# A change to a kernel

A Trainium2 kernel in raw Bass. Each change is traced through the code before it is run; then its result is given, and at the end why.

## The inputs

From the reference program:

~~~python
kernel_name = 'mk_sandwich_d1_jaxref_r2_a8ec8b'
~~~

The reference program's inputs, by name, type and shape:

~~~text
L0_attn_x: float32 [8, 2048, 512]
L0_attn_Wq: float32 [512, 512]
L0_attn_bq: float32 [512]
L0_attn_Wk: float32 [512, 512]
L0_attn_bk: float32 [512]
L0_attn_Wv: float32 [512, 512]
L0_attn_bv: float32 [512]
L0_attn_Wo: float32 [512, 512]
L0_attn_bo: float32 [512]
L0_ffn_attn_mask: bool [2048, 2048]
L0_ffn_Wg: float32 [512, 16]
L0_ffn_Wq: float32 [16, 512, 64]
L0_ffn_bq: float32 [16, 64]
L0_ffn_Wkv: float32 [16, 512, 128]
L0_ffn_bkv: float32 [16, 128]
L0_ffn_Wo: float32 [16, 64, 512]
L0_ffn_bo: float32 [512]
L0_ffn_ln_g: float32 [512]
L0_ffn_ln_b: float32 [512]
~~~

## The kernel

This version passes the check below. Parts that the changes do not touch are left out, as marked.

~~~python
from contextlib import ExitStack
import concourse.bass as bass
from concourse import mybir
F32 = mybir.dt.float32
F32R = mybir.dt.float32r
ALU = mybir.AluOpType
ACT = mybir.ActivationFunctionType
AX = mybir.AxisListType
P = 128
B, S, E = 8, 2048, 512
H = 16
D = E // H
EC = E // P
NT = B * S // P
NV = NT // 2
EPS = 1e-5
SCALE = 1.0 / float(D) ** 0.5
OFF = -float(2 ** 100)
DMA = 16
def fused(nc, xa, xt, xr, wq, wk, wv, wo, wq0, wk0, wv0, bq, bk, bv, bo, ln_g, ln_b, v_d, x_d, out):
    with ExitStack() as ctx:
        def sb(name, shape, dt=F32):
            return ctx.enter_context(nc.sbuf_tensor(name, shape, dt))
        def sem(name):
            return ctx.enter_context(nc.semaphore(name))
        def bank(name):
            return ctx.enter_context(nc.psum_tensor(name, [P, E], F32))
# ... lines 28 to 30 left out
        wo_hi, wo_lo = sb("wo_hi", [P, EC, E], F32R), sb("wo_lo", [P, EC, E], F32R)
# ... lines 32 to 35 left out
        own = sb("own", [P, 2])
        g_row = sb("g_row", [P, E])
        b_row = sb("b_row", [P, E])
# ... lines 39 to 44 left out
        xT_hi = [sb(f"xT_hi{i}", [P, EC, P], F32R) for i in range(2)]
        xT_lo = [sb(f"xT_lo{i}", [P, EC, P], F32R) for i in range(2)]
        q_sb = sb("q_sb", [P, E])
        kT = [sb(f"kT{i}", [P, 32, H]) for i in range(2)]
        qT = [sb(f"qT{i}", [P, 32, H]) for i in range(2)]
        k_bd = sb("k_bd", [P, 2, 2, E])
        p_bd = sb("p_bd", [P, 2, 2, E])
        v_tok = [sb(f"v_tok{i}", [P, E]) for i in range(2)]
# ... lines 53 to 66 stand in the diff
        ve = {k: sb(f"ve{k}", [P, 2]) for k in "XABC"}
        rs = {k: sb(f"rs{k}", [P, 2, 2]) for k in "ABC"}
# ... lines 69 to 76 left out
        ps_v, ps_k, ps_q, ps_y = bank("ps_v"), bank("ps_k"), bank("ps_q"), bank("ps_y")
        ps_s = ctx.enter_context(nc.psum_tensor("ps_s", [P, 2, E], F32))
        ps_o = ctx.enter_context(nc.psum_tensor("ps_o", [P, 2, E], F32))
# ... lines 80 to 89 left out
        b_loaded = sem("b_loaded")
        consts = sem("consts")
        own_done = sem("own_done")
        y_done = sem("y_done")
        x_first = sem("x_first")
        x_loaded = [sem(f"x_loaded{i}") for i in range(2)]
        r_loaded = [sem(f"r_loaded{i}") for i in range(2)]
        stats_done = {k: sem(f"stats_done{k}") for k in "XABC"}
# ... lines 98 to 117 left out
        s_ready = sem("s_ready")
        o_ready = sem("o_ready")
# ... lines 120 to 122 left out
        vtok_done = sem("vtok_done")
# ... lines 124 to 128 left out
        sub_done = sem("sub_done")
        exp_done = sem("exp_done")
        total_done = sem("total_done")
# ... lines 132 to 134 left out
        ohi_done = sem("ohi_done")
        olo_done = sem("olo_done")
        lny_done = sem("lny_done")
        x1_done = sem("x1_done")
        lnx_done = sem("lnx_done")
        zg_done = sem("zg_done")
        z_done = sem("z_done")
        lnz_done = sem("lnz_done")
# ... lines 143 to 153 left out
        end_g = [sem(f"end_g{i}") for i in range(4)]
        end_z = [sem(f"end_z{i}") for i in range(4)]
        end_out = [sem(f"end_out{i}") for i in range(4)]
# ... lines 157 to 163 stand in the diff
        END = NT - 4
# ... lines 165 to 177 stand in the diff
        @block.sync
        def _(sp):
            def load_x(v):
                sp.dma_start(x_in[v % 2][:, :, :], xa[v]).then_inc(x_loaded[v % 2], DMA)
            def load_xt(v):
                sp.dma_start(x_t[v % 2][:, :, :, :], xt[v]).then_inc(xt_loaded[v % 2], DMA)
            def load_r(v):
                sp.dma_start(res[:, v % 2, :, :], xr[v]).then_inc(r_loaded[v % 2], DMA)
            def load_half(k, w, i):
                sp.dma_start(raw[k][:, halves[i], :], w[:, halves[i], :]).then_inc(w_loaded[k][i], DMA)
            def rows_store(v):
                sp.wait_ge(root_done["X"], v + 1)
                if v >= 4:
                    sp.wait_ge(mr_loaded[v % 2], DMA * (v // 2 - 1))
                sp.dma_start(x_d[v % 2], mr[v % 3][:, 0:2, :].rearrange("p k j -> p (k j)")).then_inc(mr_stored[v % 2], DMA)
            def rows_load(v):
# ... lines 194 to 199 left out
            def rows_of(v):
                rows_store(v)
                rows_load(v)
            def keys_out(t):
# ... lines 204 to 212 left out
            def probs_half_out(t):
# ... lines 214 to 222 left out
            def values_back(t):
                sp.wait_ge(v_stored[t % 2], DMA * (t // 2 + 1))
                if t >= 2:
                    sp.wait_ge(o_ready, t - 1)
                sp.dma_start(v_key[t % 2][:, :, :],
                             v_d[t % 2].rearrange("(r w) (h d) -> (w h) r d", w=8, d=D)).then_inc(v_moved[t % 2], DMA)
            def next_x(v):
                sp.wait_ge(stats_done["X"], 2 * (v - 1))
                load_x(v)
            def next_xt(v):
                if v == 2:
                    sp.wait_ge(first_low, 1)
                sp.wait_ge(xlo_done, 2 * v - 3)
                load_xt(v)
            def store(v):
                sp.wait_ge(out_done, 2 * (v + 1))
                sp.dma_start(out[v], o_sb[:, v % 2, :, :]).then_inc(stored[v % 2], DMA)
# ... lines 240 to 251 left out
            sp.wait_ge(w_split, 2)
            load_half("o", wo, 0)
            load_half("o", wo, 1)
            next_x(3)
            next_xt(2)
            keys_out(0)
            sp.dma_start(bo_row[:, :], bo.rearrange("(a f) -> a f", a=1).broadcast_to([P, E])).then_inc(b_loaded, DMA)
            sp.dma_start(g_row[:, :], ln_g.rearrange("(a f) -> a f", a=1).broadcast_to([P, E])).then_inc(b_loaded, DMA)
# ... lines 260 to 310 stand in the diff
            for i in range(2):
                sp.wait_ge(stored[i], (NV // 2 + 1) * DMA)
        @block.gpsimd
        def _(pool):
            def root(k, v, scale=1.0, eps=EPS):
                pool.wait_ge(aggr_done[k], 2 * (v + 1))
                nc.gpsimd.tensor_scalar(ve[k][:, :], mv[k][:, :, 1], scale, eps, ALU.mult, ALU.add).then_inc(var_done[k], 1)
                pool.wait_ge(var_done[k], v + 1)
                nc.gpsimd.tensor_tensor(rs[k][:, v % 2, :], ve[k][:, :], minus_half[:, :], ALU.pow).then_inc(root_done[k], 1)
            def x_root(v):
                pool.wait_ge(aggr_done["X"], 2 * (v + 1))
                nc.gpsimd.tensor_scalar(ve["X"][:, :], mr[v % 3][:, 1, :], 1.0, EPS, ALU.mult, ALU.add).then_inc(var_done["X"], 1)
                pool.wait_ge(var_done["X"], v + 1)
                nc.gpsimd.tensor_tensor(mr[v % 3][:, 1:4, :], ve["X"][:, :].unsqueeze(1).to_broadcast([P, 3, 2]), x_powers[:, :, :],
                                        ALU.pow).then_inc(root_done["X"], 1)
            def x_centre(t):
# ... lines 327 to 335 left out
            def x_low(t):
                pool.wait_ge(xhi_done, t + 1)
                nc.gpsimd.tensor_tensor(xT_lo[t % 2][:, :, :], x_t[t // 2 % 2][:, t % 2, :, :],
                                        xT_hi[t % 2][:, :, :].bitcast(F32), ALU.subtract).then_inc(xlo_done, 1)
            def low_o(i):
                pool.wait_ge(w_cast, 6 + i + 1)
                nc.gpsimd.tensor_tensor(wo_lo[:, halves[i], :], raw["o"][:, halves[i], :], wo_hi[:, halves[i], :].bitcast(F32),
                                        ALU.subtract).then_inc(w_split, 1)
            def x1_add(v, j):
                pool.wait_ge(lny_done, 2 * v + j + 1)
# ... lines 346 to 358 stand in the diff
                nc.gpsimd.tensor_scalar(end_ve[k][:, i:i + 1], end_mv[k][:, i, 1:2], scale, eps, ALU.mult, ALU.add).then_inc(end_var[i], 1)
                pool.wait_ge(end_var[i], n)
                nc.gpsimd.tensor_tensor(end_rs[k][:, i:i + 1], end_ve[k][:, i:i + 1], minus_half[:, 0:1], ALU.pow).then_inc(end_root[i], 1)
            def end_x_add(t):
                v, i = t // 2, t - END
                pool.wait_ge(end_scaled[i], 1)
                pool.wait_ge(r_loaded[v % 2], DMA * (v // 2 + 1))
                nc.gpsimd.tensor_tensor(x1_of(t), x1_of(t), res[:, v % 2, t % 2, :], ALU.add).then_inc(end_x[i], 1)
# ... lines 367 to 374 left out
            def normalise(t):
                pool.wait_ge(inv_done, t + 1)
                nc.gpsimd.tensor_tensor(probs[t % 2][:, :, :, :].rearrange("p i u k -> p (i u) k"),
                                        probs[t % 2][:, :, :, :].rearrange("p i u k -> p (i u) k"),
                                        inv[t % 2][:, :, :].rearrange("p i u -> p (i u)").unsqueeze(2).to_broadcast([P, 32, H]),
                                        ALU.mult).then_inc(norm_done, 1)
# ... lines 381 to 392 left out
            nc.gpsimd.affine_select(out=block_of[:, :, :], in_=block_of[:, :, :], compare_op=ALU.is_ge, fill=0.0,
                                    base=H - 1, pattern=[[32, 4], [H, 2]], channel_multiplier=-1).then_inc(consts, 1)
            nc.gpsimd.memset(k_bd[:, :, :, :], 0.0).then_inc(k_zeroed, 1)
            x_root(0)
            nc.gpsimd.memset(p_bd[:, :, :, :], 0.0).then_inc(p_zeroed, 1)
            x_low(1)
            x_root(1)
# ... lines 400 to 469 stand in the diff
            out_add(NV - 3, 1)
            end_root_of("A", END + 2)
            end_root_of("B", END + 1, 1.0 + EPS, EPS * EPS)
            end_z_add(END)
            end_x_add(END + 2)
            end_root_of("C", END + 1)
# ... lines 476 to 485 left out
        def _(dve):
# ... lines 487 to 493 left out
            def x_moments(v):
# ... lines 495 to 523 left out
            def k_turn(t):
                dve.wait_ge(k_ready, t + 1)
                if t >= 2:
                    dve.wait_ge(k_moved[t % 2], 4 * DMA * (t // 2))
                nc.vector.transpose(kT[t % 2][:, :, :].rearrange("p n h -> p h n"),
                                    k_bank.get(t, ps_k[:, :]).rearrange("p (h d) -> p h d", d=D)).then_inc(kT_done, 1)
            def q_turn(t):
                dve.wait_ge(q_put, t + 1)
                if t >= 2:
                    dve.wait_ge(s_ready, t - 1)
                nc.vector.transpose(qT[t % 2][:, :, :].rearrange("p n h -> p h n"),
                                    q_sb[:, :].rearrange("p (h d) -> p h d", d=D)).then_inc(qT_done, 1)
            def y_in(t):
# ... lines 537 to 542 left out
                nc.vector.tensor_tensor(x1_of(t), y_bank.get(t, ps_y[:, :]), bo_row[:, :], ALU.add).then_inc(y_done, 1)
            def y_stats(t):
                v = t // 2
                dve.wait_ge(y_done, t + 1)
                if v:
                    dve.wait_ge(aggr_done["A"], 2 * v)
                nc.vector.bn_stats(st["A"][:, t % 2, :], x1[:, v % 3, t % 2, :]).then_inc(stats_done["A"], 1)
# ... lines 550 to 571 stand in the diff
                if t >= 2:
                    dve.wait_ge(p_moved[t % 2], 4 * DMA * (t // 2))
# ... lines 574 to 583 stand in the diff
                    dve.wait_ge(x1_done, 2 * v + j + 1)
                    if v:
                        dve.wait_ge(aggr_done["B"], 2 * v)
                    nc.vector.bn_stats(st["B"][:, j, :], x1[:, v % 3, j, :]).then_inc(stats_done["B"], 1)
                moments("B", v)
            def z_stats(v):
                for j in range(2):
# ... lines 591 to 602 stand in the diff
                    dve.wait_ge(y_done, t + 1)
                else:
                    dve.wait_ge(end_x[i] if k == "B" else end_z[i], 1)
                nc.vector.bn_stats(end_st[k][:, i, :], end_z_of[i] if k == "C" else x1_of(t)).then_inc(end_stats[i], 1)
# ... lines 607 to 613 left out
                nc.vector.tensor_scalar(x1_of(t), x1_of(t), end_mv["A"][:, i, 0:1], None, ALU.subtract).then_inc(end_lean[i], 1)
# ... lines 615 to 619 left out
                nc.vector.scalar_tensor_tensor(x1_of(t), x1_of(t), end_rs["A"][:, i:i + 1], res[:, v % 2, t % 2, :],
                                               ALU.mult, ALU.add).then_inc(end_x[i], 1)
# ... lines 622 to 628 left out
                nc.vector.scalar_tensor_tensor(end_z_of[i], x1_of(t), end_mv["B"][:, i, 0:1], g_row[:, :],
                                               ALU.subtract, ALU.mult).then_inc(end_g[i], 1)
# ... lines 631 to 634 left out
                nc.vector.scalar_tensor_tensor(end_z_of[i], end_z_of[i], end_rs["B"][:, i:i + 1], b_row[:, :],
                                               ALU.mult, ALU.add).then_inc(end_z[i], 1)
# ... lines 637 to 656 left out
            k_turn(0)
            low("v", 0, wv_hi, wv_lo)
            q_turn(0)
# ... lines 660 to 729 stand in the diff
            end_moments("A", END + 1)
            end_moments("B", END)
            y_in(END + 2)
            end_x_lean(END + 1)
            end_sums("A", END + 2)
# ... lines 735 to 741 stand in the diff
            y_in(END + 3)
            end_z_out(END + 1)
            end_sums("A", END + 3)
            end_sums("C", END + 1)
            end_moments("A", END + 3)
# ... lines 747 to 764 left out
            nc.vector.tensor_scalar(end_z_of[3], end_z_of[3], end_mv["C"][:, 3, 0:1], None, ALU.subtract).then_inc(end_lean[3], 1)
            dve.wait_ge(end_lean[3], 2)
            dve.wait_ge(end_root[3], 3)
            nc.vector.scalar_tensor_tensor(end_o_of[3], end_z_of[3], end_rs["C"][:, 3:4], x1_of(NT - 1), ALU.mult, ALU.add
                                           ).then_inc(end_out[3], 1)
        @block.scalar
        def _(act):
# ... lines 772 to 779 left out
            def scaled(dst, src, k, v, j):
                act.wait_ge(shift_done[k], 2 * (v + 1))
                return nc.scalar.activation(dst, src, ACT.Identity, bias=sh[k][:, v % 2, j:j + 1], scale=rs[k][:, v % 2, j:j + 1])
# ... lines 783 to 801 left out
            def cast(k, i, hi):
# ... lines 803 to 809 left out
            def q_in(t):
# ... lines 811 to 815 left out
            def v_in(t):
# ... lines 817 to 819 left out
                nc.scalar.activation(v_tok[t % 2][:, :], v_bank.get(t, ps_v[:, :]), ACT.Copy, scale=mr[t // 2 % 3][:, 2, t % 2:t % 2 + 1]
                                     ).then_inc(vtok_done, 1)
                act.wait_ge(vtok_done, t + 1)
                if t >= 2:
# ... lines 824 to 832 stand in the diff
                nc.scalar.activation(probs[t % 2][:, :, :, :], probs[t % 2][:, :, :, :], ACT.Exp, scale=SCALE
                                     ).then_inc(exp_done, 1)
            def probs_out(t):
                act.wait_ge(pT_done, t + 1)
                if t >= 2:
                    act.wait_ge(o_ready, t - 1)
# ... lines 839 to 844 left out
            def y_scaled(v):
                shift("A", v)
                for j in range(2):
                    scaled(x1[:, v % 3, j, :], x1[:, v % 3, j, :], "A", v, j).then_inc(lny_done, 1)
# ... lines 849 to 861 stand in the diff
                for c in range(2):
                    rows = slice(32 * c, 32 * c + 32)
# ... lines 864 to 894 left out
            q_in(0)
            cast("v", 1, wv_hi)
            act.wait_ge(rows_ready, 3)
            nc.scalar.copy(mr_row[1][:, :, :, :].rearrange("p n k j -> p (k j) n"), ps_y[:, :].rearrange("p (q n) -> p q n", n=P)
                           ).then_inc(rows_put, 1)
# ... lines 900 to 951 stand in the diff
            end_turn("C", END, 3, end_o_of[0], end_z_of[0])
            end_turn("C", END + 2, 2, end_o_of[2], end_z_of[2])
        @block.tensor
        def _(pe):
            def project(t, k, ps, w_hi, w_lo, ready):
                x_hi, x_lo = xT_hi[t % 2], xT_lo[t % 2]
                n = order.index(k)
                if t == 0:
                    for i, (x, w) in enumerate(((x_hi, w_hi), (x_lo, w_hi), (x_hi, w_lo))):
                        if i == 1:
                            pe.wait_ge(first_low, 1)
                        for e in range(EC):
                            if e % 2 == 0 and i != 1:
                                pe.wait_ge(w_split if i else w_cast, 2 * n + e // 2 + 1)
                            mm = nc.tensor.matmul(ps, x[:, e, :], w[:, e, :], start=i == 0 and e == 0, stop=i == 2 and e == EC - 1)
                else:
# ... lines 968 to 970 left out
                    for e in range(EC):
                        mm = nc.tensor.matmul(ps, x_lo[:, e, :], w_hi[:, e, :], start=False, stop=e == EC - 1)
                mm.then_inc(ready, 1)
            def keys(t):
# ... lines 975 to 981 left out
            def queries(t):
                if t == 0:
                    pe.wait_ge(w_even, 4)
                if t >= 2:
                    pe.wait_ge(q_put, 1 if t == 2 else t)
                project(t, "q", q_bank.get(t, ps_q[:, :]), wq_hi, wq_lo, q_ready)
            def values(t):
                if t == 0:
                    pe.wait_ge(w_even, 6)
                if t >= 2:
                    pe.wait_ge(vtok_done, 1 if t == 2 else t)
                if t == 1:
                    pe.wait_ge(rows_put, 1)
                project(t, "v", v_bank.get(t, ps_v[:, :]), wv_hi, wv_lo, v_ready)
# ... lines 996 to 1009 stand in the diff
                mm.then_inc(s_ready, 1)
# ... lines 1011 to 1044 stand in the diff
                pe.wait_ge(olo_done, t + 1)
                for a in range(EC):
                    mm = nc.tensor.matmul(to, o_lo[:, a, :], wo_hi[:, a, :], start=False, stop=a == EC - 1)
                mm.then_inc(y_ready, 1)
            def rows(v, part, to):
                for i, q in enumerate(part):
                    mm = nc.tensor.matmul(to[:, i * P:(i + 1) * P], mr[v][:, q // 2, q % 2:q % 2 + 1].to_broadcast([P, P]),
# ... lines 1052 to 1067 left out
            keys(1)
            queries(0)
            pe.wait_ge(root_done["X"], 2)
            pe.wait_ge(dev_put, 2)
# ... lines 1072 to 1114 stand in the diff
    x_d = nc.dram_tensor("x_d", (2, P, 4), F32, kind="Internal").ap()
    fused(nc, xa, xt, xr, wq, wk, wv, wo, wq0, wk0, wv0, bq, bk, bv, bo, ln_g, ln_b, v_d, x_d, out)
def kernel(**inputs):
# ... lines 1118 to 1142 left out
~~~

## The check

Each version is built for the chip and then run in the instruction-level simulator with its race detector on. The run must end, and the outputs must be finite and agree with the reference within bounds. A version can fail by a data race, a semaphore race, a deadlock, NaN or inf, wrong values, a read of memory that it has not written, or a refusal by the build. The simulator fills memory that was never written with NaN and refuses most reads of bytes that still belong to an earlier tile.

## Change 1, to the kernel above

~~~diff
--- before.py
+++ after.py
@@ -53,14 +53,14 @@
         v_key = [sb(f"v_key{i}", [P, 16, D]) for i in range(2)]
         probs = [sb(f"probs{i}", [P, 16, 2, H]) for i in range(2)]
         pT = [sb(f"pT{i}", [P, 16, 32]) for i in range(2)]
-        top = sb("top", [P, 16, 2])
-        total = sb("total", [P, 16, 2])
+        top = [sb(f"top{i}", [P, 16, 2]) for i in range(2)]
+        total = [sb(f"total{i}", [P, 16, 2]) for i in range(2)]
         inv = [sb(f"inv{i}", [P, 16, 2]) for i in range(2)]
         oT_hi = [sb(f"oT_hi{i}", [P, EC, P], F32R) for i in range(2)]
         oT_lo = [sb(f"oT_lo{i}", [P, EC, P], F32R) for i in range(2)]
         res = sb("res", [P, 2, 2, E])
         x1 = sb("x1", [P, 3, 2, E])
-        z = sb("z", [P, 2, E])
+        z = sb("z", [P, 2, 2, E])
         o_sb = sb("o_sb", [P, 2, 2, E])
         st = {k: sb(f"st{k}", [P, 2, 6]) for k in "XABC"}
         mv = {k: sb(f"mv{k}", [P, 2, 2]) for k in "ABC"}
@@ -157,7 +157,7 @@
         raw = {"k": x1[:, 0:2, :, :].rearrange("p a b e -> p (a b) e"), "q": res[:, :, :, :].rearrange("p a b e -> p (a b) e"),
                "v": o_sb[:, :, :, :].rearrange("p a b e -> p (a b) e")}
         raw["o"] = raw["k"]
-        w_0 = {"k": z[0:1, 0, :], "q": z[0:1, 1, :], "v": v_key[0][0:1, :, :].rearrange("p r d -> p (r d)")}
+        w_0 = {"k": z[0:1, 0, 0, :], "q": z[0:1, 0, 1, :], "v": v_key[0][0:1, :, :].rearrange("p r d -> p (r d)")}
         w0_bank = {"k": ps_v[:, :], "q": ps_q[:, :], "v": ps_v[:, :]}
         w_b = {"k": x1[0:1, 2, 0, :], "q": x1[0:1, 2, 1, :], "v": v_key[1][0:1, :, :].rearrange("p r d -> p (r d)")}
         order = "kqvo"
@@ -165,13 +165,21 @@
         end_z_of = [x_t[0][:, 0, :, :].rearrange("p e n -> p (e n)"), x_t[0][:, 1, :, :].rearrange("p e n -> p (e n)"),
                     x_in[0][:, 0, :], x_in[0][:, 1, :]]
         end_o_of = [o_sb[:, 0, 0, :], o_sb[:, 0, 1, :], x_in[1][:, 0, :], x_in[1][:, 1, :]]
-        y_bank = {NT - 3: ps_k[:, :], NT - 2: ps_q[:, :]}
+        y_bank = {END: ps_k[:, :], END + 1: ps_q[:, :], END + 3: ps_v[:, :]}
         def x1_of(t):
             return x1[:, t // 2 % 3, t % 2, :]
         halves = (slice(0, 2), slice(2, 4))
         k_bank, q_bank, v_bank = {1: ps_o[:, 0, :]}, {1: ps_o[:, 1, :]}, {1: ps_y[:, :]}
-        def tile(t):
-            return 0 <= t < NT
+        def half_of(t):
+            return slice(E // 2 * (t % 2), E // 2 * (t % 2) + E // 2)
+        def both(t):
+            return (t | 1) + 1
+        def mixed_in(t):
+            return ps_s[:, :, half_of(0)] if t == NT - 1 else ps_o[:, :, half_of(t)]
+        def o_turned(t):
+            return (xT_hi[0], xT_lo[0]) if t == END + 1 else (oT_hi[t % 2], oT_lo[t % 2])
+        def mixed_by(t):
+            return NT - 1 if t == NT - 2 else both(t)
         def pair(v):
             return 0 <= v < NV
         block = ctx.enter_context(nc.Block())
@@ -260,51 +268,53 @@
             sp.dma_start(b_row[:, :], ln_b.rearrange("(a f) -> a f", a=1).broadcast_to([P, E])).then_inc(b_loaded, DMA)
             keys_out(1)
             values_back(0)
-            keys_out(2)
             values_back(1)
             rows_of(2)
-            values_back(2)
             sp.wait_ge(w_split, 4)
             load_r(0)
+            keys_out(2)
             next_x(4)
             next_xt(3)
-            rows_store(3)
             keys_out(3)
-            rows_load(3)
+            rows_of(3)
             load_r(1)
-            for s in range(4, NT - 2):
-                values_back(s - 1)
-                if s % 2 == 0:
-                    v = (s - 2) // 2
-                    if 2 <= v < NV:
-                        sp.wait_ge(x1_done, 2 * (v - 1))
-                        load_r(v)
-                    v = (s + 6) // 2
-                    if v < NV:
-                        next_x(v)
-                else:
-                    v = (s - 7) // 2
-                    if pair(v):
-                        store(v)
-                    v = (s + 3) // 2
-                    if v < NV:
-                        next_xt(v)
-                keys_out(s)
-                v = (s + 3) // 2
-                if s % 2 == 1 and v < NV:
-                    rows_of(v)
+            for p in range(2, NV - 1):
+                a, b = 2 * p, 2 * p + 1
+                values_back(a - 2)
+                values_back(b - 2)
+                if p - 2 >= 2:
+                    sp.wait_ge(x1_done, 2 * (p - 3))
+                    load_r(p - 2)
+                if p + 3 < NV:
+                    next_x(p + 3)
+                if pair(p - 5):
+                    store(p - 5)
+                keys_out(a)
+                if p + 2 < NV:
+                    next_xt(p + 2)
+                    rows_store(p + 2)
+                keys_out(b)
+                if p + 2 < NV:
+                    rows_load(p + 2)
+            values_back(NT - 4)
             values_back(NT - 3)
+            sp.wait_ge(x1_done, 2 * (NV - 4))
+            load_r(NV - 3)
+            store(NV - 6)
+            keys_out(NT - 2)
             sp.wait_ge(x1_done, 2 * (NV - 3))
             load_r(NV - 2)
-            keys_out(NT - 2)
+            probs_half_out(NT - 4)
+            keys_out(NT - 1)
+            probs_half_out(NT - 3)
+            store(NV - 5)
+            values_back(NT - 2)
+            values_back(NT - 1)
+            probs_half_out(NT - 2)
+            probs_half_out(NT - 1)
             sp.wait_ge(x1_done, 2 * (NV - 2))
             load_r(NV - 1)
-            values_back(NT - 2)
-            keys_out(NT - 1)
             store(NV - 4)
-            probs_half_out(NT - 2)
-            values_back(NT - 1)
-            probs_half_out(NT - 1)
             store(NV - 3)
             for t in range(END, NT):
                 end_store(t)
@@ -346,13 +356,13 @@
                 nc.gpsimd.tensor_tensor(x1[:, v % 3, j, :], x1[:, v % 3, j, :], res[:, v % 2, j, :], ALU.add).then_inc(x1_done, 1)
             def z_add(v, j):
                 pool.wait_ge(zg_done, 2 * v + j + 1)
-                nc.gpsimd.tensor_tensor(z[:, j, :], z[:, j, :], b_row[:, :], ALU.add).then_inc(z_done, 1)
+                nc.gpsimd.tensor_tensor(z[:, v % 2, j, :], z[:, v % 2, j, :], b_row[:, :], ALU.add).then_inc(z_done, 1)
             def out_add(v, j):
                 pool.wait_ge(lnz_done, 2 * v + j + 1)
                 nc.gpsimd.tensor_tensor(o_sb[:, v % 2, j, :], o_sb[:, v % 2, j, :], x1[:, v % 3, j, :], ALU.add).then_inc(out_done, 1)
             def z_scale(v, j):
                 pool.wait_ge(lnx_done, 2 * v + j + 1)
-                nc.gpsimd.tensor_tensor(z[:, j, :], z[:, j, :], g_row[:, :], ALU.mult).then_inc(zg_done, 1)
+                nc.gpsimd.tensor_tensor(z[:, v % 2, j, :], z[:, v % 2, j, :], g_row[:, :], ALU.mult).then_inc(zg_done, 1)
             def end_root_of(k, t, scale=1.0, eps=EPS):
                 i, n = t - END, "ABC".index(k) + 1
                 pool.wait_ge(end_aggr[i], n)
@@ -400,70 +410,80 @@
             x_centre(2)
             x_centre(3)
             x_low(2)
+            x_root(2)
+            x_low(3)
             normalise(0)
-            x_root(2)
-            low_o(0)
             normalise(1)
-            x_low(3)
-            low_o(1)
-            normalise(2)
             x_root(3)
             x_centre(4)
             x_low(4)
             x_centre(5)
-            for s in range(4, NT - 2):
-                v = (s - 4) // 2
-                if s % 2 == 0 and pair(v):
+            low_o(0)
+            low_o(1)
+            for p in range(2, NV - 1):
+                a, b = 2 * p, 2 * p + 1
+                v, u = p - 3, p - 4
+                x_centre(a + 2)
+                if pair(v):
                     root("A", v)
-                if s % 2 == 1 and tile(s + 1):
-                    x_low(s + 1)
-                if tile(s - 1):
-                    normalise(s - 1)
-                v = (s + 3) // 2
-                if s % 2 == 1 and v < NV:
-                    x_root(v)
-                if s % 2 == 0 and tile(s + 1):
-                    x_low(s + 1)
-                if tile(s + 2):
-                    x_centre(s + 2)
-                v = (s - 5) // 2
-                if s % 2 == 1 and pair(v):
+                x_low(b)
+                if pair(u):
+                    if u == 0:
+                        pool.wait_ge(b_loaded, 3 * DMA)
+                    z_add(u, 0)
+                if pair(v):
+                    pool.wait_ge(r_loaded[v % 2], DMA * (v // 2 + 1))
+                    x1_add(v, 0)
+                normalise(a - 2)
+                normalise(b - 2)
+                if pair(v):
+                    x1_add(v, 1)
+                if pair(u):
+                    z_add(u, 1)
+                x_low(a + 2)
+                if pair(v):
                     root("B", v, 1.0 + EPS, EPS * EPS)
-                    if v == 0:
-                        pool.wait_ge(b_loaded, 3 * DMA)
+                if p + 2 < NV:
+                    x_root(p + 2)
+                x_centre(b + 2)
+                if pair(u):
+                    root("C", u)
                     for j in range(2):
-                        z_add(v, j)
-                v = (s - 6) // 2
-                if s % 2 == 0 and pair(v):
-                    root("C", v)
-                v = (s - 4) // 2
-                if s % 2 == 0 and pair(v):
-                    pool.wait_ge(r_loaded[v % 2], DMA * (v // 2 + 1))
-                    for j in range(2):
-                        x1_add(v, j)
-                v = (s - 6) // 2
-                if s % 2 == 0 and pair(v):
-                    for j in range(2):
-                        out_add(v, j)
-            root("A", NV - 3)
+                        out_add(u, j)
+            v, u = NV - 4, NV - 5
+            root("A", v)
+            x_low(NT - 1)
+            z_add(u, 0)
+            pool.wait_ge(r_loaded[v % 2], DMA * (v // 2 + 1))
+            x1_add(v, 0)
+            normalise(NT - 4)
             normalise(NT - 3)
-            x_low(NT - 1)
-            pool.wait_ge(r_loaded[1], DMA * (NV // 2 - 1))
+            x1_add(v, 1)
+            z_add(u, 1)
+            root("B", v, 1.0 + EPS, EPS * EPS)
+            root("C", u)
             for j in range(2):
-                x1_add(NV - 3, j)
-            root("C", NV - 4)
-            root("B", NV - 3, 1.0 + EPS, EPS * EPS)
+                out_add(u, j)
+            v, u = NV - 3, NV - 4
             for j in range(2):
-                out_add(NV - 4, j)
-            z_scale(NV - 3, 0)
+                z_add(u, j)
             normalise(NT - 2)
-            z_scale(NV - 3, 1)
+            normalise(NT - 1)
+            root("A", v)
+            root("C", u)
+            pool.wait_ge(r_loaded[v % 2], DMA * (v // 2 + 1))
             for j in range(2):
-                z_add(NV - 3, j)
+                x1_add(v, j)
+            for j in range(2):
+                out_add(u, j)
+            root("B", v, 1.0 + EPS, EPS * EPS)
+            z_scale(v, 0)
+            z_scale(v, 1)
+            for j in range(2):
+                z_add(v, j)
             end_root_of("A", END)
-            normalise(NT - 1)
+            end_x_add(END)
             root("C", NV - 3)
-            end_x_add(END)
             out_add(NV - 3, 0)
             end_root_of("A", END + 1)
             end_root_of("B", END, 1.0 + EPS, EPS * EPS)
@@ -550,22 +570,22 @@
                 if t % 2 == 1:
                     moments("A", v)
             def less_top(t):
-                scores = ps_s[:, :, 0:E // 2].rearrange("p r (i k) -> p r i k", k=H)
-                tops = top[:, :, :].rearrange("p (r i) u -> p r (i u)", r=2)
-                dve.wait_ge(s_ready, t + 1)
+                scores = ps_s[:, :, half_of(t)].rearrange("p r (i k) -> p r i k", k=H)
+                tops = top[t % 2][:, :, :].rearrange("p (r i) u -> p r (i u)", r=2)
+                dve.wait_ge(s_ready, both(t))
                 nc.vector.tensor_reduce(tops, scores, AX.X, ALU.max).then_inc(top_done, 1)
                 dve.wait_ge(top_done, t + 1)
                 nc.vector.tensor_tensor(probs[t % 2][:, :, :, :].rearrange("p (r i) u k -> p r (i u) k", r=2), scores,
                                         tops.unsqueeze(3).to_broadcast([P, 2, 16, H]), ALU.subtract).then_inc(sub_done, 1)
             def weigh(t):
                 dve.wait_ge(exp_done, t + 1)
-                nc.vector.tensor_reduce(total[:, :, :].rearrange("p i u -> p (i u)"),
+                nc.vector.tensor_reduce(total[t % 2][:, :, :].rearrange("p i u -> p (i u)"),
                                         probs[t % 2][:, :, :, :].rearrange("p i u k -> p (i u) k"), AX.X, ALU.add
                                         ).then_inc(total_done, 1)
                 dve.wait_ge(total_done, 2 * t + 1)
-                nc.vector.reciprocal(total[:, :, :], total[:, :, :]).then_inc(total_done, 1)
+                nc.vector.reciprocal(total[t % 2][:, :, :], total[t % 2][:, :, :]).then_inc(total_done, 1)
                 dve.wait_ge(total_done, 2 * t + 2)
-                nc.vector.tensor_tensor(inv[t % 2][:, :, :], total[:, :, :], own[:, :].unsqueeze(1).to_broadcast([P, 16, 2]),
+                nc.vector.tensor_tensor(inv[t % 2][:, :, :], total[t % 2][:, :, :], own[:, :].unsqueeze(1).to_broadcast([P, 16, 2]),
                                         ALU.mult).then_inc(inv_done, 1)
             def p_turn(t):
                 dve.wait_ge(norm_done, t + 1)
@@ -574,10 +594,10 @@
                 nc.vector.transpose(pT[t % 2][:, :, :], probs[t % 2][:, :, :, :].rearrange("p i u k -> p i (u k)")
                                     ).then_inc(pT_done, 1)
             def o_low(t):
-                dve.wait_ge(ohi_done, t + 1)
-                nc.vector.tensor_tensor(oT_lo[t % 2][:, :, :].rearrange("p a (r n) -> p r a n", r=2),
-                                        ps_o[:, :, 0:E // 2].rearrange("p r (a n) -> p r a n", a=EC),
-                                        oT_hi[t % 2][:, :, :].rearrange("p a (r n) -> p r a n", r=2).bitcast(F32),
+                dve.wait_ge(ohi_done, mixed_by(t))
+                nc.vector.tensor_tensor(o_turned(t)[1][:, :, :].rearrange("p a (r n) -> p r a n", r=2),
+                                        mixed_in(t).rearrange("p r (a n) -> p r a n", a=EC),
+                                        o_turned(t)[0][:, :, :].rearrange("p a (r n) -> p r a n", r=2).bitcast(F32),
                                         ALU.subtract).then_inc(olo_done, 1)
             def x1_stats(v):
                 for j in range(2):
@@ -591,12 +611,12 @@
                     dve.wait_ge(z_done, 2 * v + j + 1)
                     if v:
                         dve.wait_ge(aggr_done["C"], 2 * v)
-                    nc.vector.bn_stats(st["C"][:, j, :], z[:, j, :]).then_inc(stats_done["C"], 1)
+                    nc.vector.bn_stats(st["C"][:, j, :], z[:, v % 2, j, :]).then_inc(stats_done["C"], 1)
                 moments("C", v)
             def z_scale(v):
                 for j in range(2):
                     dve.wait_ge(lnx_done, 2 * v + j + 1)
-                    nc.vector.tensor_tensor(z[:, j, :], z[:, j, :], g_row[:, :], ALU.mult).then_inc(zg_done, 1)
+                    nc.vector.tensor_tensor(z[:, v % 2, j, :], z[:, v % 2, j, :], g_row[:, :], ALU.mult).then_inc(zg_done, 1)
             def end_sums(k, t):
                 i, n = t - END, "ABC".index(k)
                 if k == "A":
@@ -660,70 +680,85 @@
             low("v", 1, wv_hi, wv_lo)
             k_turn(1)
             q_turn(1)
+            x_moments(2)
+            k_turn(2)
             less_top(0)
+            less_top(1)
             weigh(0)
-            x_moments(2)
-            p_turn(0)
-            k_turn(2)
-            less_top(1)
             weigh(1)
             q_turn(2)
+            p_turn(0)
             p_turn(1)
-            o_low(0)
-            less_top(2)
             x_moments(3)
-            weigh(2)
             k_turn(3)
-            p_turn(2)
             q_turn(3)
-            o_low(1)
-            y_in(0)
-            y_stats(0)
-            for s in range(4, NT - 2):
-                y_in(s - 3)
-                less_top(s - 1)
-                y_stats(s - 3)
-                weigh(s - 1)
-                k_turn(s)
-                p_turn(s - 1)
-                o_low(s - 2)
-                v = (s - 5) // 2
-                if s % 2 == 1 and pair(v):
+            for p in range(2, NV - 1):
+                a, b = 2 * p, 2 * p + 1
+                v, u = p - 3, p - 4
+                if pair(v):
+                    y_in(b - 6)
+                    y_stats(b - 6)
+                less_top(a - 2)
+                less_top(b - 2)
+                o_low(a - 4)
+                o_low(b - 4)
+                k_turn(a)
+                weigh(a - 2)
+                weigh(b - 2)
+                q_turn(a)
+                p_turn(a - 2)
+                p_turn(b - 2)
+                if pair(v):
                     x1_stats(v)
-                v = (s - 6) // 2
-                if s % 2 == 0 and pair(v):
-                    z_stats(v)
-                v = (s + 4) // 2
-                if s % 2 == 0 and v < NV:
-                    x_moments(v)
-                q_turn(s)
-                v = (s - 5) // 2
-                if s % 2 == 1 and pair(v):
+                k_turn(b)
+                if p + 2 < NV:
+                    x_moments(p + 2)
+                y_in(a - 4)
+                y_stats(a - 4)
+                if pair(u):
+                    z_stats(u)
+                q_turn(b)
+                if pair(v):
                     z_scale(v)
+            v, u = NV - 4, NV - 5
+            y_in(NT - 7)
+            y_stats(NT - 7)
+            less_top(NT - 4)
+            less_top(NT - 3)
+            o_low(NT - 6)
+            o_low(NT - 5)
+            k_turn(NT - 2)
+            weigh(NT - 4)
+            weigh(NT - 3)
+            q_turn(NT - 2)
+            p_turn(NT - 4)
+            p_turn(NT - 3)
+            k_turn(NT - 1)
+            x1_stats(v)
+            z_stats(u)
+            q_turn(NT - 1)
+            z_scale(v)
+            less_top(NT - 2)
+            less_top(NT - 1)
+            y_in(NT - 6)
+            weigh(NT - 2)
+            weigh(NT - 1)
+            o_low(NT - 4)
+            y_stats(NT - 6)
+            p_turn(NT - 2)
+            p_turn(NT - 1)
+            o_low(NT - 3)
             y_in(NT - 5)
-            less_top(NT - 3)
             y_stats(NT - 5)
-            weigh(NT - 3)
-            k_turn(NT - 2)
-            p_turn(NT - 3)
-            z_stats(NV - 4)
-            q_turn(NT - 2)
-            o_low(NT - 4)
-            x1_stats(NV - 3)
-            k_turn(NT - 1)
-            less_top(NT - 2)
-            weigh(NT - 2)
-            o_low(NT - 3)
-            q_turn(NT - 1)
-            p_turn(NT - 2)
+            v, u = NV - 3, NV - 4
+            z_stats(u)
             y_in(END)
-            less_top(NT - 1)
             end_sums("A", END)
+            x1_stats(v)
             end_moments("A", END)
-            weigh(NT - 1)
-            z_stats(NV - 3)
-            p_turn(NT - 1)
             o_low(NT - 2)
+            o_low(NT - 1)
+            z_stats(v)
             y_in(END + 1)
             end_sums("A", END + 1)
             end_sums("B", END)
@@ -735,7 +770,6 @@
             end_x_out(END + 1)
             end_moments("A", END + 2)
             end_sums("B", END + 1)
-            o_low(NT - 1)
             end_moments("B", END + 1)
             end_z_scaled(END)
             end_z_lean(END + 1)
@@ -824,9 +858,9 @@
                     act.wait_ge(v_moved[t % 2], DMA * (t // 2))
                 nc.scalar.dma_start(v_d[t % 2], v_tok[t % 2][:, :]).then_inc(v_stored[t % 2], DMA)
             def o_high(t):
-                act.wait_ge(o_ready, t + 1)
-                nc.scalar.activation(oT_hi[t % 2][:, :, :].rearrange("p a (r n) -> p r a n", r=2),
-                                     ps_o[:, :, 0:E // 2].rearrange("p r (a n) -> p r a n", a=EC), ACT.Copy
+                act.wait_ge(o_ready, mixed_by(t))
+                nc.scalar.activation(o_turned(t)[0][:, :, :].rearrange("p a (r n) -> p r a n", r=2),
+                                     mixed_in(t).rearrange("p r (a n) -> p r a n", a=EC), ACT.Copy
                                      ).then_inc(ohi_done, 1)
             def exponent(t):
                 act.wait_ge(sub_done, t + 1)
@@ -849,13 +883,13 @@
             def x1_scaled(v):
                 shift("B", v)
                 for j in range(2):
-                    scaled(z[:, j, :], x1[:, v % 3, j, :], "B", v, j).then_inc(lnx_done, 1)
+                    scaled(z[:, v % 2, j, :], x1[:, v % 3, j, :], "B", v, j).then_inc(lnx_done, 1)
             def z_scaled(v):
                 shift("C", v)
                 if v >= 2:
                     act.wait_ge(stored[v % 2], DMA * (v // 2))
                 for j in range(2):
-                    scaled(o_sb[:, v % 2, j, :], z[:, j, :], "C", v, j).then_inc(lnz_done, 1)
+                    scaled(o_sb[:, v % 2, j, :], z[:, v % 2, j, :], "C", v, j).then_inc(lnz_done, 1)
             def probs_half_out(t):
                 act.wait_ge(pT_done, t + 1)
                 act.wait_ge(o_ready, t - 1)
@@ -900,52 +934,70 @@
             q_in(1)
             x_high(2)
             v_in(0)
+            v_in(1)
+            x_high(3)
             exponent(0)
-            v_in(1)
-            cast("o", 0, wo_hi)
-            cast("o", 1, wo_hi)
-            probs_out(0)
             exponent(1)
             q_in(2)
-            x_high(3)
+            v_in(2)
+            probs_out(0)
             probs_out(1)
-            v_in(2)
-            o_high(0)
-            exponent(2)
             q_in(3)
-            o_high(1)
-            probs_out(2)
             x_high(4)
             v_in(3)
-            for s in range(4, NT - 1):
-                x_high(s + 1)
-                o_high(s - 2)
-                exponent(s - 1)
-                v = (s - 4) // 2
-                if s % 2 == 0:
+            cast("o", 0, wo_hi)
+            x_high(5)
+            cast("o", 1, wo_hi)
+            for p in range(2, NV - 1):
+                a, b = 2 * p, 2 * p + 1
+                v, u = p - 3, p - 4
+                o_high(a - 4)
+                o_high(b - 4)
+                exponent(a - 2)
+                exponent(b - 2)
+                if pair(v):
                     y_scaled(v)
-                probs_out(s - 1)
-                q_in(s)
-                v_in(s)
-                v = (s - 5) // 2
-                if s % 2 == 1 and pair(v):
+                q_in(a)
+                v_in(a)
+                x_high(a + 2)
+                probs_out(a - 2)
+                probs_out(b - 2)
+                if pair(v):
                     x1_scaled(v)
-                v = (s - 6) // 2
-                if s % 2 == 0 and pair(v):
-                    z_scaled(v)
-            x1_scaled(NV - 3)
+                q_in(b)
+                if pair(u):
+                    z_scaled(u)
+                v_in(b)
+                x_high(b + 2)
+            v, u = NV - 4, NV - 5
+            o_high(NT - 6)
+            o_high(NT - 5)
+            exponent(NT - 4)
+            exponent(NT - 3)
+            y_scaled(v)
+            q_in(NT - 2)
+            v_in(NT - 2)
+            probs_half_out(NT - 4)
+            probs_half_out(NT - 3)
+            q_in(NT - 1)
+            x1_scaled(v)
+            z_scaled(u)
             exponent(NT - 2)
+            o_high(NT - 4)
+            exponent(NT - 1)
             o_high(NT - 3)
-            q_in(NT - 1)
+            v_in(NT - 1)
+            v, u = NV - 3, NV - 4
             probs_half_out(NT - 2)
-            exponent(NT - 1)
-            v_in(NT - 1)
+            probs_half_out(NT - 1)
+            y_scaled(v)
+            z_scaled(u)
             o_high(NT - 2)
+            o_high(NT - 1)
+            x1_scaled(v)
             end_turn("A", END, 1, x1_of(END), x1_of(END))
             z_scaled(NV - 3)
-            probs_half_out(NT - 1)
             end_turn("B", END, 2, end_z_of[0], x1_of(END))
-            o_high(NT - 1)
             end_turn("A", END + 2, 1, x1_of(END + 2), x1_of(END + 2))
             act.wait_ge(stored[0], DMA * (NV // 2 - 1))
             end_turn("C", END + 1, 1, end_o_of[1], end_z_of[1])
@@ -996,14 +1048,15 @@
             def scores(t):
                 pe.wait_ge(qT_done, t + 1)
                 pe.wait_ge(k_moved[t % 2], 4 * DMA * (t // 2 + 1))
-                if t:
+                if t % 2 == 0 and t:
                     pe.wait_ge(sub_done, t)
+                to = ps_s[:, :, half_of(t)]
                 for a in range(4):
                     for c in range(4):
                         n = 8 * a + 2 * c
                         for r in range(2):
                             half = slice(64 * r, 64 * r + 64)
-                            mm = nc.tensor.matmul(ps_s[32 * c:32 * c + 32, r, a * 64:a * 64 + 64],
+                            mm = nc.tensor.matmul(to[32 * c:32 * c + 32, r, a * 64:a * 64 + 64],
                                                   qT[t % 2][half, n:n + 2, :].rearrange("p n h -> p (n h)"),
                                                   k_bd[half, t % 2, :, n * H:n * H + 32], start=True, stop=True,
                                                   tile_position=(64 * r, 32 * c), skip_group_check=True)
@@ -1011,34 +1064,39 @@
             def mixed(t):
                 pe.wait_ge(v_moved[t % 2], DMA * (t // 2 + 1))
                 pe.wait_ge(p_moved[t % 2], 4 * DMA * (t // 2 + 1))
-                if t:
-                    pe.wait_ge(olo_done, t)
-                else:
+                if t == 0:
                     pe.wait_ge(kT_done, 2)
                     pe.wait_ge(q_put, 2)
+                elif t == NT - 1:
+                    pe.wait_ge(sub_done, NT)
+                elif t % 2 == 0:
+                    pe.wait_ge(olo_done, t)
+                to = mixed_in(t)
                 for a in range(4):
                     for g in range(4):
                         n = 8 * (g // 2) + 2 * a + g % 2
                         for r in range(2):
                             half = slice(64 * r, 64 * r + 64)
-                            mm = nc.tensor.matmul(ps_o[32 * g:32 * g + 32, r, a * 64:a * 64 + 64],
+                            mm = nc.tensor.matmul(to[32 * g:32 * g + 32, r, a * 64:a * 64 + 64],
                                                   v_key[t % 2][half, 4 * g + a, :], p_bd[half, t % 2, :, 32 * n:32 * n + 32],
                                                   start=True, stop=True, tile_position=(64 * r, 32 * g), skip_group_check=True)
                 mm.then_inc(o_ready, 1)
             def output(t):
                 pe.wait_ge(ohi_done, t + 1)
-                if t == NT - 3:
+                if t == END:
                     pe.wait_ge(kT_done, NT)
-                elif t == NT - 2:
+                elif t == END + 1:
                     pe.wait_ge(q_put, NT)
-                elif t == NT - 1:
-                    pe.wait_ge(y_done, END + 1)
+                elif t == END + 2:
+                    pe.wait_ge(y_done, END)
+                elif t == END + 3:
+                    pe.wait_ge(vtok_done, NT)
                 elif t:
                     pe.wait_ge(y_done, t)
                 else:
                     pe.wait_ge(w_split, 8)
                     pe.wait_ge(vtok_done, 2)
-                o_hi, o_lo, to = oT_hi[t % 2], oT_lo[t % 2], y_bank.get(t, ps_y[:, :])
+                o_hi, o_lo, to = o_turned(t)[0], o_turned(t)[1], y_bank.get(t, ps_y[:, :])
                 for a in range(EC):
                     nc.tensor.matmul(to, o_hi[:, a, :], wo_hi[:, a, :], start=a == 0, stop=False)
                     nc.tensor.matmul(to, o_hi[:, a, :], wo_lo[:, a, :], start=False, stop=False)
@@ -1072,43 +1130,50 @@
             rows(1, range(4), ps_y)
             queries(1)
             values(0)
-            scores(0)
             values(1)
             keys(2)
+            scores(0)
             scores(1)
             queries(2)
             values(2)
-            mixed(0)
-            scores(2)
             keys(3)
             queries(3)
-            mixed(1)
-            output(0)
             values(3)
-            output(1)
-            for s in range(4, NT - 2):
-                scores(s - 1)
-                mixed(s - 2)
-                keys(s)
-                queries(s)
-                values(s)
-                output(s - 2)
+            for p in range(2, NV - 1):
+                a, b = 2 * p, 2 * p + 1
+                scores(a - 2)
+                scores(b - 2)
+                mixed(a - 4)
+                mixed(b - 4)
+                keys(a)
+                queries(a)
+                values(a)
+                keys(b)
+                output(a - 4)
+                queries(b)
+                values(b)
+                output(b - 4)
+            scores(NT - 4)
             scores(NT - 3)
-            mixed(NT - 4)
+            mixed(NT - 6)
+            mixed(NT - 5)
             keys(NT - 2)
             queries(NT - 2)
             values(NT - 2)
             keys(NT - 1)
+            queries(NT - 1)
+            output(NT - 6)
             scores(NT - 2)
+            scores(NT - 1)
+            mixed(NT - 4)
             mixed(NT - 3)
-            queries(NT - 1)
+            values(NT - 1)
+            output(NT - 5)
             output(NT - 4)
-            scores(NT - 1)
-            values(NT - 1)
+            output(NT - 3)
             mixed(NT - 2)
-            output(NT - 3)
+            mixed(NT - 1)
             output(NT - 2)
-            mixed(NT - 1)
             output(NT - 1)
 def build(nc, xa, xt, xr, wq, wk, wv, wo, wq0, wk0, wv0, bq, bk, bv, bo, ln_g, ln_b, out):
     v_d = nc.dram_tensor("v_d", (2, P, E), F32, kind="Internal").ap()
~~~

### Trace

1. Hunks in order.
 - Buffers: `top` and `total` become pairs; `z` gains a pair axis; `w_0` is re-indexed.
 - Helpers: `y_bank` covers END, END+1, END+3 (ps_k, ps_q, ps_v); `half_of`, `both`, `mixed_in`, `o_turned`, `mixed_by` are new; `tile` goes.
 - SP queue: loops over pairs p = 2..62, with a new tail.
 - Pool: `z` indices, pair loop, tail.
 - Vector: `less_top`, `weigh`, `o_low`, `z` indices, pair loop, tail.
 - Scalar: `o_high`, `z` indices, order. Tensor: waits of `scores`, `mixed`, `output`, and order.

2. Constants: NT=128, NV=64, END=124. Growth per partition is 128+128+4096 = 4352 bytes. Several allocations are left out, so the total cannot be formed.

3. Can `scores` overwrite unread scores? ps_s is two banks, each split into halves of 256 columns. Even t waits `sub_done, t`; t=2 needs 2, so `less_top(0)` and `less_top(1)` have both read. Odd t has no wait but follows the even one on the tensor queue, where the PSUM page states that matmuls start and complete in program order. `less_top(t)` waits `both(t)`: s_ready 2 for t=0 and 1, 128 for 126 and 127. No matmul writes these banks while Vector reads.

4. Same question for ps_o. `mixed(0)` keeps `kT_done, 2` and `q_put, 2`; `mixed(2)` waits olo_done 2. `o_high(0)` and `o_high(1)` wait o_ready 2, and `o_low(0)` waits ohi_done 2, so Scalar has finished both halves before Vector reads that bank. The Trainium skill's PSUM page counts read against read in one bank as a collision; this wait keeps them apart. At the end `mixed(126)` waits olo_done 126; `mixed(127)` writes ps_s half 0 after `sub_done, NT`. `o_low(126)` needs ohi_done 127 only, yet `o_high(127)` then reads ps_s, another bank.

5. Is oT_hi overwritten while `output` reads it? `o_high(t)` has no wait on `output(t - 2)` other than by tensor order. In the loop `mixed(a - 4)` comes a trip after `output(a - 6)` and `output(b - 6)`, so o_ready covers them. In the tail `mixed(125)` precedes `output(123)`: `o_high(125)` into oT_hi[1] would collide. But `o_turned(125)` is xT_hi[0], xT_lo[0]. Their last readers, the projections of tile 126, precede `mixed(125)`, and `o_high(125)` waits o_ready 126. `x_low(126)` also read xT_hi[0], but `keys(126)` consumes its result first. `o_high(126)` follows `mixed(126)`, after `output(124)`; `o_high(127)` follows `mixed(127)`, after `output(123)`. That suspicion closes.

6. Output banks. `output(124)` into ps_k waits kT_done 128; 125 into ps_q waits q_put 128; 127 into ps_v waits vtok_done 128. `output(126)` returns to ps_y, last read by `y_in(123)`; y_done counts tiles in order, so `y_done, END` = 124 covers it.

7. z halves. At trip p, `x1_scaled(v)` writes z[v%2] before `z_scaled(v - 1)` reads z[(v-1)%2]: different halves. The older user of the same half, `z_scaled(v - 2)`, is waited for by `out_add(v - 2)` on Pool, ahead of the `root("B", v)` that `x1_scaled(v)` waits for, and its shift follows `z_stats(v - 2)`. `w_0` uses z pair 0 only at start. Each first read, `z_scale`, waits lnx_done.

8. Prologue deadlock? `less_top(0)` needs `scores(1)`, after `keys(2)`; that needs `x_high(2)` and `x_low(2)`, both earlier on their queues. `k_turn(2)` waits k_moved from `keys_out(0)`, early on SP. `x_high(3)` needs `values(1)`, ahead of `scores(0)`. SP's `rows_of(2)` needs `x_root(2)`, fed by `x_moments(2)`, now before `k_turn(2)`. `w_split, 4` is met by weights k and q. `low_o` follows `x_centre(5)`, while its cast follows `x_high(5)`; the direction agrees.

9. Trip p=2 (a=4, b=5): `values_back(2)` waits o_ready 1, i.e. `mixed(0)`, which needs values and probabilities 0, both sent in the prologue. `scores(3)` needs `keys_out(3)`, also sent. Pair guards skip v=-1 and `y_in(-1)`. `output(0)` waits w_split 8, so x1's use as raw "o" is over before `y_in(0)`.

10. Middle trip p=30 (a=60, b=61, v=27, u=26). Vector's `y_in(55)` uses last trip's `output(55)`; `root("A",27)` follows `y_stats(55)`; then `y_scaled(27)`, `x1_add`, `x1_stats(27)`, `root("B",27)`, `x1_scaled(27)`. `x_low(62)`, before root B, needs `x_high(62)`, which precedes `x1_scaled` on Scalar. `root("C",26)` needs `z_stats(26)`, after `y_in(56)`; `output(56)` needs `keys(61)` and y_done 56, both reachable. `x_root(32)` needs `x_moments(32)`, after `k_turn(61)`. `z_scaled(26)` needs stored[0] at 13 stores, pairs 0..24; `store(24)` was trip 29. `load_r(28)` waits x1_done 54, pairs to 26, met in trip 29. No cycle appears.

11. Tail on SP: `load_r(62)` waits x1_done 122, `x1_add(60)`, which follows `normalise(125)` and needs no `keys_out(127)`. `probs_half_out(124)` runs on both SP and Scalar, so p_moved can gain its share from each. `store(59)` needs `z_scaled(59)`, after `q_in(127)`; `queries(127)` precedes `output(122)`, whose y_done 122 comes from `y_in(121)`. `mixed(125)` needs `probs_half_out(125)`, issued before `store(59)`.

12. Tail elsewhere: `exponent(127)` follows `o_high(124)`, needing o_ready 126, free of tile 127 probabilities. `p_turn(126)` follows `o_low(124)`, needing `o_high(125)`: reachable. `x1_stats(61)` needs `y_scaled(61)`, after `probs_half_out(127)` and thus `p_turn(127)`, earlier on Vector. `x1_scaled(61)` needs o_ready 128; `mixed(126)` needs `o_low(125)`, also earlier. `z_stats(61)` needs `z_add(61)`, after `x1_scaled(61)`. `end_x_add(124)` expects 32 loads on r_loaded[0], pairs 0,2..62: right.

13. Buffers by parity: `less_top(126)` rewrites probs[0] after `p_turn(124)` on Vector, behind its own wait on `top_done`, whose reduce comes after `p_turn(124)`; `weigh(126)` rewrites inv[0], and `p_turn(124)` had waited for normalise. `p_turn(126)` waits 63 complete moves. Slot x1[2] for pair 62 follows `out_add(59)`; the wait inside `y_in` is in lines left out.

14. Forecast: no fault is met on the printed lines. The riskiest access is `o_high(125)` writing xT_hi[0], closed by `act.wait_ge(o_ready, mixed_by(t))` behind the projections of tile 126. Remaining doubt is hidden waits and space.

Verdict before the run: it passes the check (chance of passing: 80 in 100).

### Result

The version passed the check.

## Why change 1 passed

A near version failed with a data race:

~~~text
PsumBankConflict: PSUM bank conflict (core 0): DVE READ(ps_o) and the earlier Activation READ(ps_o) both use PSUM bank 6, partitions 0-31, and nothing orders them: the earlier instruction is Activation instruction #55 and engine DVE is only synchronized with Activation instructions through #54.
Prior Instruction I-11051 : ACT Activation wait:S[o_ready]>=2 out=[dt.float32r@oT_hi1_set:[[512, 128], [64, 2], [128, 4], [1, 64]]] in=[dt.float32@ps_o_set+256:[[1024, 128], [512, 2], [1, 256]], 0, 1, 0] func=ActivationFunctionType.Copy  update:S[ohi_done]++1
[cut]
~~~

From that version to this one (the hunks that bear on the fault; 7 others are left out):

~~~diff
--- before.py
+++ after.py
@@ -177,4 +177,6 @@
         def mixed_in(t):
             return ps_s[:, :, half_of(0)] if t == NT - 1 else ps_o[:, :, half_of(t)]
+        def o_turned(t):
+            return (xT_hi[0], xT_lo[0]) if t == END + 1 else (oT_hi[t % 2], oT_lo[t % 2])
         def mixed_by(t):
             return NT - 1 if t == NT - 2 else both(t)
@@ -593,8 +595,8 @@
                                     ).then_inc(pT_done, 1)
             def o_low(t):
-                dve.wait_ge(ohi_done, t + 1)
-                nc.vector.tensor_tensor(oT_lo[t % 2][:, :, :].rearrange("p a (r n) -> p r a n", r=2),
+                dve.wait_ge(ohi_done, mixed_by(t))
+                nc.vector.tensor_tensor(o_turned(t)[1][:, :, :].rearrange("p a (r n) -> p r a n", r=2),
                                         mixed_in(t).rearrange("p r (a n) -> p r a n", a=EC),
-                                        oT_hi[t % 2][:, :, :].rearrange("p a (r n) -> p r a n", r=2).bitcast(F32),
+                                        o_turned(t)[0][:, :, :].rearrange("p a (r n) -> p r a n", r=2).bitcast(F32),
                                         ALU.subtract).then_inc(olo_done, 1)
             def x1_stats(v):
@@ -858,5 +860,5 @@
             def o_high(t):
                 act.wait_ge(o_ready, mixed_by(t))
-                nc.scalar.activation(oT_hi[t % 2][:, :, :].rearrange("p a (r n) -> p r a n", r=2),
+                nc.scalar.activation(o_turned(t)[0][:, :, :].rearrange("p a (r n) -> p r a n", r=2),
                                      mixed_in(t).rearrange("p r (a n) -> p r a n", a=EC), ACT.Copy
                                      ).then_inc(ohi_done, 1)
@@ -1095,5 +1097,5 @@
                     pe.wait_ge(w_split, 8)
                     pe.wait_ge(vtok_done, 2)
-                o_hi, o_lo, to = oT_hi[t % 2], oT_lo[t % 2], y_bank.get(t, ps_y[:, :])
+                o_hi, o_lo, to = o_turned(t)[0], o_turned(t)[1], y_bank.get(t, ps_y[:, :])
                 for a in range(EC):
                     nc.tensor.matmul(to, o_hi[:, a, :], wo_hi[:, a, :], start=a == 0, stop=False)
~~~

The place that could most easily break is the pair layout of `ps_o`: tiles 0 and 1 lie in two halves of the same banks, so Scalar's read for one tile can meet Vector's read for the other. The line that prevents it is `dve.wait_ge(ohi_done, mixed_by(t))` in `o_low`. For t=0, `mixed_by(0)` is `both(0)` = 2, so both `o_high` copies have finished before Vector reads either half.

The near version had `dve.wait_ge(ohi_done, t + 1)`, which is 1 for t=0. Its message names Activation #55, with `S[o_ready]>=2`, `oT_hi1` and `ps_o_set+256`, which is `o_high(1)`. Vector was ordered only through #54, likely `o_high(0)`. The Vector instruction is cut from the message; likely it is `o_low(0)`. The rule comes from the message and from the PSUM page, which counts two reads by different engines in one bank and quadrant as a collision, even in disjoint columns.

The same edit adds `o_turned`. Without it `o_high(125)` would write `oT_hi[1]` after `mixed(125)`, while `output(123)`, issued later on the tensor queue, still reads it. The near run stopped before that point: not run. The passing version sends tile END + 1 to `xT_hi[0]` and `xT_lo[0]`.

The trace in hindsight. Step 4 decided it: it takes ohi_done 2 for `o_low(0)` and names read against read in one bank, the near version's fault. Step 5 closes the second hazard, `oT_hi[1]` for tile 125.

One statement is false. Step 8: "its cast follows `x_high(5)`". The Scalar queue has `cast("o", 0, wo_hi)` before `x_high(5)`; only `cast("o", 1, wo_hi)` follows it. No cycle arises from this.

Steps 2, 7, 8 and 13 rested partly on left-out lines: the other allocations, `shift`, `x_high` and `x_centre`, and the wait inside `y_in`. The pass settles the doubt in step 14 about space and, for the simulator, the one about hidden waits; about those waits it settles nothing for the chip.

To carry over. When two tiles are packed into halves of one PSUM bank, check that the later engine's read waits for the other engine's earlier accesses to both halves, and that a reordered tail still keeps each rotated buffer's last reader ahead of its next writer.
